# A change to a kernel

A Trainium2 kernel in raw Bass. Each change is traced through the code before it is run; then its result is given, and at the end why.

## The inputs

From the reference program:

~~~python
kernel_name = 'mk_prb_d1_jaxref_r8_8d8976'
~~~

The reference program's inputs, by name, type and shape:

~~~text
L0_attn_x: float32 [16, 256, 128]
L0_attn_Wq: float32 [1024, 128]
L0_attn_Wk: float32 [1024, 128]
L0_attn_Wv: float32 [1024, 128]
L0_attn_Wa: float32 [1024, 128]
L0_attn_ba: float32 [1024]
L0_attn_Wb: float32 [16, 128]
L0_attn_bb: float32 [16]
L0_attn_Wg: float32 [16, 128]
L0_attn_bg: float32 [16]
L0_attn_WaR: float32 [1024, 128]
L0_attn_baR: float32 [1024]
L0_attn_Wo: float32 [128, 1024]
L0_attn_ln_w: float32 [128]
L0_attn_ln_b: float32 [128]
L0_ffn_w1_w: float32 [512, 128]
L0_ffn_w1_s: float32 [512]
L0_ffn_w2_w: float32 [512, 128]
L0_ffn_w2_s: float32 [512]
L0_ffn_h1_w: float32 [512, 512]
L0_ffn_h1_s: float32 [512]
L0_ffn_h2_w: float32 [512, 512]
L0_ffn_h2_s: float32 [512]
L0_ffn_w3_w: float32 [128, 512]
L0_ffn_w3_s: float32 [128]
~~~

## The kernel

This version passes the check below. Parts that the changes do not touch are left out, as marked.

~~~python
import math
from contextlib import ExitStack
import numpy as np
import concourse.bass as bass
from concourse import mybir
F32 = mybir.dt.float32
I32 = mybir.dt.int32
ALU = mybir.AluOpType
ACT = mybir.ActivationFunctionType
AX = mybir.AxisListType
P = 128
B, T, DM = 16, 256, 128
H, DH = 16, 64
DI = H * DH
HID = 512
NBLK = B * T // P
QD = H // 4
NQ = B * QD
LAST = NQ - 1
C = 64
NCH = T // C
SUB = 32
MID = SUB // 2 - 1
BASE = 16
NM = 2 * NCH * 2
RING = 4
EPS = 1e-5
NORM_MIN2 = 1e-24
NORM_SHIFT = 20
EXP_MAX = 180.0
FFN_TOK = 512
GROUPS = B * T // FFN_TOK
LANE_STEPS = 2 * (BASE - 1) + 1
OPS = 6
LANE_W = BASE * SUB
LANE_RUN = LANE_W - BASE
WCOLS = 5 * 256
KF_S, QF_S, KP_S, KF_R, QF_R = range(5)
M_ID, M_BD, M_TRI, M_Z0, M_Z1 = 0, 128, 256, 448, 480
NCONST = 512
SEMAPHORES = {
    "ld_const": "constants loaded", "ld_x0": "x of the first group loaded", "ld_x": "x of the other groups loaded",
    "ld_up": "weights and scales of FFN's first layer loaded", "ld_h1": "those of the second", "ld_h2": "those of the third", "ld_w3": "those of the last",
    "ld_small": "norm's affine, beta's, gamma's and the decays' biases, beta's and gamma's weights loaded",
    "dve_link": "VectorE's last step of the norms", "consts_set": "VectorE's small constants", "root_set": "ScalarE's first root",
    "stat_ready": "variances (first group, other groups, second norm)", "rstd_sq": "deviations", "xn_ready": "normed rows",
    "xnT_ps": "four norm tiles turned in PSUM", "xnT_sb": "they are in SBUF",
    "bg_ps": "beta's and gamma's products of 32 chunks", "bg_add": "their biases added", "bg_ready": "beta and gamma in place", "nba": "negated decay biases",
    "up_ps": "up and gate products of 128 hidden units", "silu_sb": "silu of the gate", "h1_sb": "hidden layer 1",
    "g1_ps": "products of layer 2", "g1_sb": "their gelu", "g2_ps": "products of layer 3", "g2_sb": "their gelu",
# ... lines 51 to 90 left out
def delta_rule_layer(nc, x, win, woT, wbg_in, bbg_in, nb_in, lnw, lnb,
                     w1T, w2T, h1T, h2T, w3T, s1, s2, sh1, sh2, s3, consts, out):
    ctx = ExitStack()
    with ctx:
        def sb(name, cols, dt=F32, rows=P):
            return ctx.enter_context(nc.sbuf_tensor(name, [rows, cols], dt))
        bank = [ctx.enter_context(nc.psum_tensor(f"bank{i}", [P, 512], F32)) for i in range(8)]
        s = {name: ctx.enter_context(nc.semaphore(name)) for name in SEMAPHORES}
# ... lines 99 to 108 left out
        def v3(ap, a):
            return ap.rearrange("p (a c) -> p a c", a=a)
        def v4(ap, a, b):
            return ap.rearrange("p (a b c) -> p a b c", a=a, b=b)
        block = ctx.enter_context(nc.Block())
        with ExitStack() as px:
            def sx(name, cols):
                return px.enter_context(nc.sbuf_tensor(name, [P, cols], F32))
# ... lines 117 to 119 left out
        def ring(name, n, cols):
            return [sb(f"{name}{i}", cols) for i in range(n)]
        AS = ring("AS", 3, NCH * 2 * 3 * C)
        AR = ring("AR", 3, NCH * 2 * 2 * C)
        rst = sb("rst", 2 * T)
        XF = sb("XF", NM * C)
        lane_x = sb("lane_x", LANE_W)
        lane_id = sb("lane_id", BASE * BASE)
        wt = sb("wt", WCOLS)
        wo = sb("wo", 2 * DM)
        ea = sb("ea", 4 * T)
        with ExitStack() as pa:
            def sa(name, cols):
                return pa.enter_context(nc.sbuf_tensor(name, [P, cols], F32))
            bsum = sa("bsum", 16 * NQ)
            xnT = sa("xnT", B * T)
            st = sa("st", 4 * NBLK)
            w1 = sa("w1", HID)
            w2 = sa("w2", HID)
            hw1 = sa("hw1", 4 * HID)
            hw2 = sa("hw2", 4 * HID)
            w3 = sa("w3", 4 * DM)
            sc = sa("sc", 16)
            s3b = sa("s3b", DM)
            silu = sa("silu", 4 * FFN_TOK)
            hA = sa("hA", 4 * FFN_TOK)
            hB = sa("hB", 4 * FFN_TOK)
            dn = sa("dn", FFN_TOK)
        with ExitStack() as pb:
            def sbb(name, cols, rows=P):
                return pb.enter_context(nc.sbuf_tensor(name, [rows, cols], F32))
            def ringb(name, n, cols):
                return [sbb(f"{name}{i}", cols) for i in range(n)]
            q = sbb("q", 2 * T)
            n2 = sbb("n2", 2 * T)
            kn = sbb("kn", 2 * T)
            ksq = kn
            ea1 = sbb("ea1", 2 * (T - C))
            dk = sbb("dk", 4 * T + 2 * T + NM)
            cum = sbb("cum", 4 * T)
            erel = sbb("erel", 4 * T)
            ek = sbb("ek", 4 * T + 2 * T + NM)
            efull = sbb("efull", 4 * (T - C))
            Kt = sbb("Kt", NM * 96)
            kend = sbb("kend", 4 * (T - C))
            kq = sbb("kq", 5 * 2 * T)
            KQF = ringb("KQF", RING, 5 * 2 * (T - C))
            dec = ringb("dec", RING, NM)
            vt = ringb("vt", RING, 2 * T)
            kendT = ringb("kendT", 3, 4 * (T - C))
            lane_n = sbb("lane_n", LANE_W)
            lane_t = sbb("lane_t", 64)
            Zf = ringb("Zf", 2, NM * C)
            P0 = dk
            Xc = sbb("Xc", NM * SUB)
            P1 = Xc
            Sst = ringb("Sst", 2, P)
            Rst = ringb("Rst", 2, P)
            wS = ringb("wS", 2, P)
            yS = ringb("yS", 2, P)
            wR = ringb("wR", 2, P)
            yR = ringb("yR", 2, P)
            rS = ringb("rS", 2, P)
            oS = sbb("oS", 2 * T)
        n_dram = nc.dram_tensor("n_dram", (2, 4, NM, SUB, SUB), F32).ap()
        x_dram = nc.dram_tensor("x_dram", (2, 4, NM, SUB, SUB), F32).ap()
        PA0, PA1, PR0, PR1, IV, SB, RB, OB = bank
        hd = [slice(h * DH, (h + 1) * DH) for h in range(2)]
        def kqf(n, kind, p, c):
            o = (kind * 2 + p) * (T - C) + (c - 1) * C
            return KQF[n % RING][:, o:o + C]
        def prod(n, y, c, p, kind):
            o = ((c * 2 + p) * (3 - y) + kind) * C
            return (AS, AR)[y][n % 3][:, o:o + C]
        def zf(n, y, c, p):
            m = y * 2 * NCH + c * 2 + p
            return Zf[n % 2][:, m * C:(m + 1) * C]
        def pc(t, p):
            return t[:, p * DH:(p + 1) * DH]
        def on(n):
            return 0 <= n <= LAST
        def need(eng, name, value):
            if value > 0:
                eng.wait_ge(s[name], value)
        @block.sync
        def _(sp):
            def tiles(t, lo, hi):
                return t[:, lo * DM:hi * DM].rearrange("p (n m) -> p n m", n=hi - lo), x[lo * P:hi * P, :].rearrange("(n p) m -> p n m", p=P)
            sp.dma_start(*tiles(xa, 0, 4)).then_inc(s["ld_x0"], 16)
            sp.dma_start(w1[:, :], w1T).then_inc(s["ld_up"], 16)
            sp.dma_start(sc[:, 0:4], s1).then_inc(s["ld_up"], 16)
            sp.dma_start(sc[:, 4:8], s2).then_inc(s["ld_up"], 16)
            sp.dma_start(v3(hw1[:, :], 4), h1T.rearrange("(k p) n -> p k n", p=P)).then_inc(s["ld_h1"], 16)
            sp.dma_start(sc[:, 8:12], sh1).then_inc(s["ld_h1"], 16)
            sp.dma_start(v3(hw2[:, :], 4), h2T.rearrange("(k p) n -> p k n", p=P)).then_inc(s["ld_h2"], 16)
            sp.dma_start(sc[:, 12:16], sh2).then_inc(s["ld_h2"], 16)
            sp.dma_start(v3(w3[:, :], 4), w3T.rearrange("(k p) n -> p k n", p=P)).then_inc(s["ld_w3"], 16)
            sp.dma_start(s3b[:, :], s3.partition_broadcast(P)).then_inc(s["ld_w3"], 16)
            sp.dma_start(lnp[:, 0:1], lnw).then_inc(s["ld_small"], 16)
            sp.dma_start(lnp[:, 1:2], lnb).then_inc(s["ld_small"], 16)
# ... lines 220 to 225 left out
            def load_weights(n):
                need(sp, "v_ps", n)
                sp.dma_start(wt[:, :], win[(n // B) * P:(n // B + 1) * P, :]).then_inc(s["w_loaded"], 16)
            def load_wo(n):
                need(sp, "out_ps", n)
                sp.dma_start(v3(wo[:, :], 2), woT[(n // B) * 2 * P:(n // B + 1) * 2 * P, :].rearrange("(p r) m -> r p m", p=2)).then_inc(s["wo_loaded"], 16)
# ... lines 232 to 264 left out
            def store(n):
                b = n % B
                need(sp, "acc_add", n + 1)
                sp.dma_start(out[b * T:(b + 1) * T, :].rearrange("(n p) m -> p n m", p=P), v3(acc[:, b * T:(b + 1) * T], 2)).then_inc(s["stored"], 16)
            def body(k):
                b = on(k + 2)
                if b:
                    blocks_out(k + 2, 0)
                    blocks_out(k + 2, 1)
                    lanes_in(k + 2)
                    lanes_out(k + 2)
                if on(k + 5) and (k + 5) % B == 0:
                    load_weights(k + 5)
                if on(k + 1) and (k + 1) % B == 0:
                    load_wo(k + 1)
                if on(k - 1) and k - 1 >= (QD - 1) * B:
                    store(k - 1)
# ... lines 282 to 286 left out
        def _(pe):
# ... lines 288 to 296 left out
            def turn_xn(gr):
                pe.wait_ge(s["xn_ready"], 1 if gr == 0 else 2)
                turn(gr, xc, gr)
            def turn_xh(gr):
                pe.wait_ge(s["xn_ready"], 3)
                turn(8 + gr, sq, gr)
            def beta_gamma(half):
                pe.wait_ge(s["xnT_sb"], 16)
                pe.wait_ge(s["ld_small"], 16 * 6)
                if half:
                    pe.wait_ge(s["bg_add"], 1)
                for n in range(half * 32, half * 32 + 32):
                    for h in range(2):
                        ins = pe.matmul(bank[7][hd[h], (n % 32) * 16:(n % 32 + 1) * 16], xhT[:, n * C:(n + 1) * C], wbg[:, h * H:(h + 1) * H], start=True, stop=True)
                ins.then_inc(s["bg_ps"], 1)
            def first_layer(g):
                if g == 0:
                    pe.wait_ge(s["ld_up"], 16 * 4)
                pe.wait_ge(s["xnT_sb"], g + 1)
                for o in range(4):
                    n = 4 * g + o
                    if n >= 2:
                        pe.wait_ge(s["h1_sb"], n - 1)
                    tok = xnT[:, g * FFN_TOK:(g + 1) * FFN_TOK]
                    pe.matmul(bank[2 * (o % 2)][:, :], w1[:, o * P:(o + 1) * P], tok, start=True, stop=True)
                    pe.matmul(bank[2 * (o % 2) + 1][:, :], w2[:, o * P:(o + 1) * P], tok, start=True, stop=True).then_inc(s["up_ps"], 1)
            def second_layer(g):
                if g == 0:
                    pe.wait_ge(s["ld_h1"], 16 * 2)
                for o in range(4):
                    if o < 2 and g:
                        pe.wait_ge(s["g2_sb"], 4 * g - 2 + o + 1)
                    if o >= 2:
                        pe.wait_ge(s["g1_sb"], 4 * g + o - 1)
                    for k in range(4):
                        if o == 0:
                            pe.wait_ge(s["h1_sb"], 4 * g + k + 1)
                        ins = pe.matmul(bank[4 + o % 2][:, :], hw1[:, k * HID + o * P:k * HID + (o + 1) * P], hA[:, k * FFN_TOK:(k + 1) * FFN_TOK], start=(k == 0), stop=(k == 3))
                    ins.then_inc(s["g1_ps"], 1)
            def third_layer(g):
                if g == 0:
                    pe.wait_ge(s["ld_h2"], 16 * 2)
                for o in range(4):
                    pe.wait_ge(s["g1_sb"], 4 * g + 3 + (o > 0))
                    if o >= 2:
                        pe.wait_ge(s["g2_sb"], 4 * g + o - 1)
                    for k in range(4):
                        if o == 0 and k == 3:
                            pe.wait_ge(s["g1_sb"], 4 * g + 4)
                        ins = pe.matmul(bank[4 + o % 2][:, :], hw2[:, k * HID + o * P:k * HID + (o + 1) * P], hB[:, k * FFN_TOK:(k + 1) * FFN_TOK], start=(k == 0), stop=(k == 3))
                    ins.then_inc(s["g2_ps"], 1)
            def last_layer(g):
                if g == 0:
                    pe.wait_ge(s["ld_w3"], 16 * 2)
                else:
                    pe.wait_ge(s["down_used"], g)
                for tb in range(4):
                    for k in range(4):
                        if tb == 0:
                            pe.wait_ge(s["g2_sb"], 4 * g + k + 1)
                        ins = pe.matmul(bank[6][:, tb * P:(tb + 1) * P], hA[:, k * FFN_TOK + tb * P:k * FFN_TOK + (tb + 1) * P], w3[:, k * DM:(k + 1) * DM], start=(k == 0), stop=(k == 3))
                ins.then_inc(s["down_ps"], 1)
            turn_xn(0)
            for g in range(GROUPS):
                first_layer(g)
                if 1 <= g <= 2:
                    turn_xn(3 * g - 1)
                elif 3 <= g <= 5:
                    turn_xh(3 * g - 9)
                elif g == 6:
                    beta_gamma(1)
                second_layer(g)
                if 1 <= g <= 2:
                    turn_xn(3 * g)
                elif 3 <= g <= 5:
                    turn_xh(3 * g - 8)
                third_layer(g)
                if g <= 2:
                    turn_xn(3 * g + 1)
                elif 3 <= g <= 4:
                    turn_xh(3 * g - 7)
                elif g == 5:
                    beta_gamma(0)
                last_layer(g)
            pe.wait_ge(s["ffn_added"], GROUPS)
            pe.wait_ge(s["bg_add"], 2)
            def xh(n):
                return xhT[:, (n % B) * T:(n % B + 1) * T]
            def wcol(kind, p):
                return wt[:, kind * 256 + p * P:kind * 256 + (p + 1) * P]
            def project_kq(n):
                need(pe, "w_loaded", (n // B + 1) * 16)
                need(pe, "kT_sb", 2 * (n - 1))
                need(pe, "kn", n)
                need(pe, "vt_sb", n)
                for p in range(2):
                    ins = pe.matmul(PA0[:, p * T:(p + 1) * T], wcol(1, p), xh(n), start=True, stop=True)
                ins.then_inc(s["k_ps"], 1)
                for p in range(2):
                    ins = pe.matmul(PA1[:, p * T:(p + 1) * T], wcol(0, p), xh(n), start=True, stop=True)
                ins.then_inc(s["q_ps"], 1)
            def project_a(n):
                need(pe, "q_sb", n + 1)
                for p in range(2):
                    ins = pe.matmul(PA1[:, p * T:(p + 1) * T], wcol(2, p), xh(n), start=True, stop=True)
                ins.then_inc(s["a_ps"], 1)
            def norms(n):
                need(pe, "k_sq", n + 1)
                need(pe, "er_sb", n + 1)
                pe.matmul(PA1[:, :], cst[:, M_BD:M_BD + P], ksq[:, :], start=True, stop=True).then_inc(s["n2_ps"], 1)
            def project_r(n):
                need(pe, "ea_sb", n + 1)
                for p in range(2):
                    ins = pe.matmul(PA1[:, p * T:(p + 1) * T], wcol(3, p), xh(n), start=True, stop=True)
                ins.then_inc(s["r_ps"], 1)
            def project_v(n):
                need(pe, "n2_cl", n + 1)
                for c in range(NCH):
                    for h in range(2):
                        ins = pe.matmul(PA1[hd[h], c * P:(c + 1) * P], xh(n)[:, c * C:(c + 1) * C], wt[:, 4 * 256 + h * P:4 * 256 + (h + 1) * P],
                                        start=True, stop=True)
                ins.then_inc(s["v_ps"], 1)
            def turn_kend(n):
                need(pe, "kend", n + 1)
                need(pe, "kn", min(n + 2, NQ))
                need(pe, "vt_sb", min(n + 2, NQ))
                for y in range(2):
                    for m in range(6):
                        for h in range(2):
                            ins = pe.matmul((PA0, PA1)[y][hd[h], m * DH:(m + 1) * DH], kend[hd[h], (y * 6 + m) * C:(y * 6 + m + 1) * C],
                                            ident[hd[h], hd[h]], start=True, stop=True)
                    ins.then_inc(s["kT_ps"], 1)
            def products(n, g):
                y, chunks = (0, (g,)) if g < NCH else (1, (2 * (g - NCH), 2 * (g - NCH) + 1))
                kinds, kq_first = (3, 0) if y == 0 else (2, 3)
                dst = (PR0, PR1)[g % 2]
                need(pe, "kp", n + 1)
                need(pe, "qq", n + 1)
                need(pe, "kdiag", n + 1)
                need(pe, "kfar", n + 1)
                need(pe, "pr_sb", OPS * n + g - 1)
                for ci, c in enumerate(chunks):
                    for p in range(2):
                        m = (y * 2 + p) * NCH + c
                        o = (ci * 2 + p) * kinds * C
                        for i in range(2):
                            for h in range(2):
                                rhs = v3(kq[hd[h], :], 5)[:, kq_first:kq_first + kinds, p * T + c * C + i * SUB:p * T + c * C + (i + 1) * SUB]
                                ins = pe.matmul(v3(dst[hd[h], o:o + kinds * C], kinds)[:, :, i * SUB:(i + 1) * SUB],
                                                Kt[hd[h], m * 96 + i * SUB:m * 96 + i * SUB + C], rhs, start=True, stop=True)
                ins.then_inc(s["pr_ps"], 1)
# ... lines 448 to 460 left out
            def level0_zd(n):
                need(pe, "p0_sb", n + 1)
                need(pe, "zt", n + 1)
                for m in range(NM):
                    for h in range(2):
                        ins = pe.matmul(IV[hd[h], m * SUB:(m + 1) * SUB], P0[hd[h], m * C:(m + 1) * C],
                                        v4(Zf[n % 2][hd[h], :], NM, 2)[:, m, :, BASE:], start=True, stop=True)
                ins.then_inc(s["zd0"], 1)
# ... lines 469 to 508 left out
            def s_s(n, c):
                need(pe, "sy_sb", 4 * n + c + 1)
                need(pe, "kT_sb", 2 * n + 2)
                for p in range(2):
                    for h in range(2):
                        o = (p * 3 + c) * C
                        ins = pe.matmul(SB[hd[h], 2 * P + p * DH:2 * P + (p + 1) * DH], kendT[n % 3][hd[h], o:o + C], pc(yS[c % 2], p)[hd[h], :],
                                        start=True, stop=True)
                ins.then_inc(s["ss_ps"], 1)
# ... lines 518 to 669 left out
                if d:
                    s_o(k, 0)
                    s_y(k, 1)
                if e:
                    project_out(k - 1)
                if d:
                    s_s(k, 1)
                if b:
                    products(k + 2, 5)
            for k in range(-3, LAST + 3):
                body(k)
        @block.vector
        def _(dve):
            chain = [0]
            def link(ins):
                chain[0] += 1
                ins.then_inc(s["dve_link"], 1)
                dve.wait_ge(s["dve_link"], chain[0])
            def norm(i, src, cen, tmp, dst, lo, hi):
                def n3(t):
                    return t[:, lo * DM:hi * DM].rearrange("p (n m) -> p n m", n=hi - lo)
                def bc(col):
                    return col.unsqueeze(2).to_broadcast([P, hi - lo, DM])
# ... lines 693 to 697 left out
                link(dve.tensor_reduce(var, n3(tmp), axis=AX.X, op=ALU.add))
                dve.tensor_scalar(var, var, 1.0 / DM, None, ALU.mult).then_inc(s["stat_ready"], 1)
                dve.wait_ge(s["rstd_sq"], i + 1)
                link(dve.reciprocal(rstd, std))
                dve.tensor_tensor(n3(dst), n3(cen), bc(rstd), ALU.mult).then_inc(s["xn_ready"], 1)
            def hidden(g):
                for o in range(4):
                    n = 4 * g + o
                    dve.wait_ge(s["silu_sb"], n + 1)
                    if g:
                        dve.wait_ge(s["down_ps"], g)
                    dve.scalar_tensor_tensor(out=hA[:, o * FFN_TOK:(o + 1) * FFN_TOK], in0=bank[2 * (o % 2) + 1][:, :], scalar=sc[:, 4 + o:5 + o],
                                             in1=silu[:, o * FFN_TOK:(o + 1) * FFN_TOK], op0=ALU.mult, op1=ALU.mult).then_inc(s["h1_sb"], 1)
            def add_bias(half):
                dve.wait_ge(s["ld_small"], 16 * 6)
                dve.wait_ge(s["bg_ps"], half + 1)
                dve.tensor_tensor(v3(bsum[:, half * 512:(half + 1) * 512], 32), v3(bank[7][:, :], 32),
                                  bbg[:, :].unsqueeze(1).to_broadcast([P, 32, 4 * QD]), ALU.add).then_inc(s["bg_add"], 1)
            def add_ffn(g):
                dve.wait_ge(s["ld_w3"], 16 * 2)
                dve.wait_ge(s["down_ps"], g + 1)
                dve.tensor_tensor(v3(dn[:, :], 4), v3(bank[6][:, :], 4), s3b[:, :].unsqueeze(1).to_broadcast([P, 4, DM]), ALU.mult).then_inc(s["down_used"], 1)
                dve.wait_ge(s["down_used"], g + 1)
                dve.wait_ge(s["acc_init"], 1)
                av = acc[:, g * FFN_TOK:(g + 1) * FFN_TOK]
                dve.tensor_tensor(av, av, dn[:, :], ALU.add).then_inc(s["ffn_added"], 1)
            dve.memset(small[:, 0:1], 1.0)
            dve.memset(small[:, 1:2], 0.5 * NORM_SHIFT * math.log(2.0))
# ... lines 726 to 729 left out
            for g in range(GROUPS):
# ... lines 731 to 735 left out
                    dve.tensor_tensor(acc[:, :], xa[:, :], xc[:, :], ALU.add).then_inc(s["acc_init"], 1)
                elif g == 1:
                    dve.wait_ge(s["acc_init"], 1)
                    norm(2, xc, sq, xa, sq, 0, NBLK)
                    dve.wait_ge(s["ld_small"], 16 * 6)
                    dve.tensor_scalar(nba[:, :], nba[:, :], -1.0, None, ALU.mult).then_inc(s["nba"], 1)
                elif g == 6:
                    add_bias(0)
                    add_bias(1)
                add_ffn(g)
            dve.wait_ge(s["ffn_added"], GROUPS)
            dve.wait_ge(s["bg_ready"], 1)
            dve.wait_ge(s["ready"], 1)
            cum_m = cum[:, :].rearrange("p (m i t) -> p m i t", m=NM, i=2)
            def clamp_s(n):
                need(dve, "ea_sb", n + 1)
                dve.tensor_scalar(ea[:, 0:2 * T], ea[:, 0:2 * T], EXP_MAX, None, ALU.min).then_inc(s["cl_s"], 1)
            def clamp_r(n):
                need(dve, "er_sb", n + 1)
                dve.tensor_scalar(ea[:, 2 * T:], ea[:, 2 * T:], EXP_MAX, None, ALU.min).then_inc(s["cl_r"], 1)
            def clamp_norms(n):
                need(dve, "n2_ps", n + 1)
                need(dve, "kn", n)
                dve.tensor_scalar(n2[:, :], PA1[:, :], NORM_MIN2, None, ALU.max).then_inc(s["n2_cl"], 1)
            def norm_k(n):
                need(dve, "rn_sb", n + 1)
                need(dve, "kfull", n)
                need(dve, "kfar", n)
                dve.tensor_tensor(kn[:, :], PA0[:, :], n2[:, :], ALU.mult).then_inc(s["kn"], 1)
            def running_sums(n, y):
                need(dve, ("ls_sb", "lr_sb")[y], n + 1)
                if y == 0:
                    need(dve, "e_full", n)
                    need(dve, "dfar", n)
                o = slice(y * 2 * T, (y + 1) * 2 * T)
                dve.tensor_tensor_scan(cum[:, o], rst[:, :], dk[:, o], 0.0, ALU.mult, ALU.add).then_inc(s["cum"], 1)
            def from_anchors(n):
                need(dve, "cum", 2 * n + 2)
                cv = cum[:, :].rearrange("p (g t) -> p g t", t=SUB)
                dve.tensor_tensor(dk[:, 0:4 * T].rearrange("p (g t) -> p g t", t=SUB), cv,
                                  cv[:, :, MID:MID + 1].to_broadcast([P, 2 * NM, SUB]), ALU.subtract).then_inc(s["dm"], 1)
            def both(t):
                return t[:, :].unsqueeze(1).to_broadcast([P, 2, 2 * T])
            def scale_blocks(n, y):
                need(dve, "pr_sb", OPS * n + (NCH, OPS)[y])
                nv = (AS, AR)[y][n % 3][:, :].rearrange("p (c r k t) -> p c r k t", c=NCH, r=2, t=C)[:, :, :, 0, :]
                bv = betas[:, n * NM + y * 8:n * NM + y * 8 + 8].rearrange("p (r c) -> p c r", r=2).unsqueeze(3).to_broadcast([P, NCH, 2, C])
                dve.tensor_tensor(nv, nv, bv, ALU.mult).then_inc(s["n_sb"], 1)
# ... lines 784 to 791 left out
            def operands_k(n):
                need(dve, "e_rel", n + 1)
                need(dve, "kn", n + 1)
                need(dve, "pr_ps", OPS * n)
                dve.tensor_tensor(v3(kq[:, :], 5)[:, 0:4:3, :], v3(erel[:, :], 2), both(kn), ALU.mult).then_inc(s["kk"], 1)
            def operands_q(n):
                need(dve, "e_rel", n + 1)
                need(dve, "q_sb", n + 1)
                need(dve, "pr_ps", OPS * n)
                dve.tensor_tensor(v3(kq[:, :], 5)[:, 1:5:3, :], v3(erel[:, :], 2), both(q), ALU.mult).then_inc(s["qq"], 1)
            def operands_prev(n):
                need(dve, "kk", n + 1)
                kv = v3(kq[:, :], 5)
                dve.scalar_tensor_tensor(out=kv[:, 2], in0=ea[:, 0:2 * T], scalar=1.0, in1=kv[:, 0], op0=ALU.add, op1=ALU.mult).then_inc(s["kp"], 1)
# ... lines 806 to 814 left out
            def turn_inverse(n):
                need(dve, "x_in", (n + 1) * 4 * 16)
                need(dve, "ry_ps", 4 * (n - 1))
                dve.transpose(Zf[n % 2][:, :], XF[:, :]).then_inc(s["zt"], 1)
            def level0(n):
                need(dve, "zd0", n + 1)
                need(dve, "zt", n + 1)
                mask = v3(cst[:, M_Z0:M_Z0 + SUB].bitcast(I32), 2).unsqueeze(1).to_broadcast([P, NM, 2, BASE])
                src = v4(IV[:, :], NM, 2)
                zv = Zf[n % 2][:, :].rearrange("p (m i e t) -> p m i e t", m=NM, i=2, e=2)[:, :, :, 1, :]
                dve.copy_predicated(zv, mask, src).then_inc(s["z0"], 1)
            def turn_level0(n):
                need(dve, "z0", n + 1)
                need(dve, "nx1", n)
                dve.transpose(v3(Xc[:, :], NM), v3(Zf[n % 2][:, :], NM)[:, :, 0:SUB]).then_inc(s["xc"], 1)
            def level1(n):
                need(dve, "zd1", n + 1)
                mask = cst[:, M_Z1:M_Z1 + SUB].bitcast(I32).unsqueeze(1).to_broadcast([P, NM, SUB])
                dve.copy_predicated(v3(Zf[n % 2][:, :], NM)[:, :, SUB:], mask, v3(IV[:, :], NM)).then_inc(s["z1"], 1)
            def s_right(n, c):
                need(dve, "sw_ps", 3 * n + c)
                dve.tensor_tensor(wS[c % 2][:, :], vt[n % RING][:, c * P:(c + 1) * P], SB[:, 0:P], ALU.subtract).then_inc(s["sw_sb"], 1)
# ... lines 837 to 847 left out
            def s_clip(n, c):
                need(dve, "sp_ps", 4 * n + c + 1)
                left = SB[:, 3 * P:4 * P]
                dve.tensor_tensor(left, vt[n % RING][:, c * P:(c + 1) * P], left, ALU.subtract).then_inc(s["sr_sub"], 1)
                need(dve, "sr_sub", 4 * n + c + 1)
                dve.tensor_scalar(rS[c % 2][:, :], left, 1.0, -1.0, ALU.min, ALU.max).then_inc(s["r_sb"], 1)
            def r_right(n, c):
                need(dve, "rw_ps", 3 * n + c)
                need(dve, "r_sb", 4 * n + c + 1)
                dve.tensor_tensor(wR[c % 2][:, :], rS[c % 2][:, :], RB[:, 0:P], ALU.subtract).then_inc(s["rw_sb"], 1)
            def r_state(n, c):
                need(dve, "rs_ps", 3 * n + c + 1)
                if c == 0:
                    dve.tensor_copy(Rst[1][:, :], RB[:, 2 * P:3 * P]).then_inc(s["rs_sb"], 1)
                else:
                    need(dve, "rs_sb", 3 * n + c)
                    need(dve, "e_full", n + 1)
                    for p in range(2):
                        o = (2 + p) * NCH + c
                        ins = dve.scalar_tensor_tensor(out=pc(Rst[(c + 1) % 2], p), in0=pc(Rst[c % 2], p), scalar=dec[n % RING][:, o:o + 1],
                                                       in1=RB[:, 2 * P + p * DH:2 * P + (p + 1) * DH], op0=ALU.mult, op1=ALU.add)
                    ins.then_inc(s["rs_sb"], 1)
            def s_solved(n, c):
                need(dve, "sy_ps", 4 * n + c + 1)
                bv = betas[:, n * NM + 0 + c:n * NM + 0 + c + 5:4]
                dve.tensor_tensor(v3(yS[c % 2][:, :], 2), v3(SB[:, P:2 * P], 2), bv.unsqueeze(2).to_broadcast([P, 2, DH]), ALU.mult).then_inc(s["sy_sb"], 1)
            def r_solved(n, c):
                need(dve, "ry_ps", 4 * n + c + 1)
                bv = betas[:, n * NM + 8 + c:n * NM + 8 + c + 5:4]
                dve.tensor_tensor(v3(yR[c % 2][:, :], 2), v3(RB[:, P:2 * P], 2), bv.unsqueeze(2).to_broadcast([P, 2, DH]), ALU.mult).then_inc(s["ry_sb"], 1)
            def add_out(n):
                need(dve, "out_ps", n + 1)
                need(dve, "acc_add", n)
                t = acc[:, (n % B) * T:(n % B + 1) * T]
                dve.tensor_tensor(t, t, IV[:, 0:T], ALU.add).then_inc(s["acc_add"], 1)
# ... lines 883 to 960 left out
                    clamp_r(k + 3)
                    clamp_norms(k + 3)
                if e:
                    s_solved(k - 1, 3)
                if a:
                    running_sums(k + 3, 0)
                    running_sums(k + 3, 1)
                if e:
                    r_state(k - 1, 2)
            for k in range(-3, LAST + 3):
                body(k)
        @block.gpsimd
        def _(pool):
            def far(n):
                need(pool, "cum", 2 * n + 2)
                need(pool, "e_k", n)
                cm = v3(cum[:, :], NM)
                anchor = cm[:, :, SUB + MID:SUB + MID + 1]
                pool.tensor_tensor(v3(dk[:, 4 * T:6 * T], NM), cm[:, :, 0:SUB], anchor.to_broadcast([P, NM, SUB]), ALU.subtract)
                pool.tensor_tensor(v3(dk[:, 6 * T:], NM), anchor, cm[:, :, C - 1:C], ALU.subtract).then_inc(s["dfar"], 1)
            def against_state(n):
# ... lines 982 to 987 left out
                ef = v4(efull[:, :], 2, 2)
                def late(t):
                    return v3(t[:, :], 2)[:, :, C:].unsqueeze(1).to_broadcast([P, 2, 2, T - C])
                pool.tensor_tensor(kv[:, KF_S:KF_R + 1:3], ef, late(kn), ALU.mult).then_inc(s["kf"], 1)
                pool.tensor_tensor(kv[:, QF_S:QF_R + 1:3], ef, late(q), ALU.mult)
                need(pool, "kf", n + 1)
                need(pool, "ea1", n + 1)
                pool.tensor_tensor(kv[:, KP_S], v3(ea1[:, :], 2), kv[:, KF_S], ALU.mult).then_inc(s["kfull"], 1)
            def far_half(n):
                need(pool, "e_k", n + 1)
                need(pool, "kn", n + 1)
                need(pool, "pr_ps", OPS * n)
                need(pool, "kend", n)
                pool.tensor_tensor(v4(Kt[:, :], 2, 8)[:, :, :, SUB:2 * SUB], v4(ek[:, 4 * T:6 * T], 2, 8),
                                   v3(kn[:, :], 8)[:, :, 0:SUB].unsqueeze(1).to_broadcast([P, 2, 8, SUB]), ALU.mult).then_inc(s["kfar"], 1)
            def small_inverses(n):
                L = P
# ... lines 1005 to 1009 left out
                for m in range(BASE - 1):
# ... lines 1011 to 1016 left out
                    pool.tensor_tensor(xv[:, m + 1:, 0:m + 1], xv[:, m + 1:, 0:m + 1], tv, ALU.subtract).then_inc(s["lane_step"], 1)
            def body(k):
                a, l = on(k + 3), on(k + 1)
                if l:
                    small_inverses(k + 1)
                if a:
                    far(k + 3)
                    against_state(k + 3)
                    far_half(k + 3)
# ... lines 1026 to 1030 left out
            pool.wait_ge(s["xnT_ps"], 16)
            for t in [lane_id, lane_x, XF]:
                pool.memset(t[:, :], 0.0)
            pool.drain().then_inc(s["zeroed"], 1)
            pool.wait_ge(s["zeroed"], 1)
            pool.memset(rst[:, 0:2 * T:C], 0.0)
            pool.memset(lane_id[:, 0:BASE * BASE:BASE + 1], 1.0)
            pool.drain().then_inc(s["ready"], 1)
            pool.wait_ge(s["ready"], 1)
            pool.wait_ge(s["ffn_added"], GROUPS)
            pool.wait_ge(s["bg_ready"], 1)
            for k in range(-3, LAST + 3):
                body(k)
        @block.scalar
        def _(act):
            act.dma_start(cst[:, :], consts).then_inc(s["ld_const"], 16)
            act.dma_start(w2[:, :], w2T).then_inc(s["ld_up"], 16)
            act.dma_start(xa[:, 4 * DM:].rearrange("p (n m) -> p n m", n=NBLK - 4), x[4 * P:, :].rearrange("(n p) m -> p n m", p=P)).then_inc(s["ld_x"], 16)
            act.wait_ge(s["consts_set"], 1)
            act.activation(small[:, 3:4], small[:, 2:3], ACT.Sqrt, bias=small[:, 2:3]).then_inc(s["root_set"], 1)
            def roots(i, lo, hi):
                act.wait_ge(s["stat_ready"], i + 1)
                act.activation(st[:, 2 * NBLK + lo:2 * NBLK + hi], st[:, NBLK + lo:NBLK + hi], ACT.Sqrt, bias=small[:, 2:3]).then_inc(s["rstd_sq"], 1)
            def keep_xn(gr):
                act.wait_ge(s["xnT_ps"], gr + 1)
                act.activation(xnT[:, gr * 512:(gr + 1) * 512], bank[7][:, :], ACT.Copy).then_inc(s["xnT_sb"], 1)
            def keep_xh(gr):
                act.wait_ge(s["ld_small"], 16 * 6)
                act.wait_ge(s["xnT_ps"], 8 + gr + 1)
                act.activation(xhT[:, gr * 512:(gr + 1) * 512], bank[7][:, :], ACT.Identity, scale=lnp[:, 0:1], bias=lnp[:, 1:2]).then_inc(s["xnT_sb"], 1)
            def squash(half):
                act.wait_ge(s["bg_add"], half + 1)
                src = bsum[:, half * 512:(half + 1) * 512].rearrange("p (b c g r) -> p g b c r", b=B // 2, c=NCH, g=QD)
                dst = betas[:, :].rearrange("p (g b r c) -> p g b c r", g=QD, b=B, r=4)
                for g in range(QD):
                    ins = act.activation(dst[:, g, half * (B // 2):(half + 1) * (B // 2)], src[:, g], ACT.Sigmoid)
                if half:
                    ins.then_inc(s["bg_ready"], 1)
            def silus(g):
                for o in range(4):
                    act.wait_ge(s["up_ps"], 4 * g + o + 1)
                    act.activation(silu[:, o * FFN_TOK:(o + 1) * FFN_TOK], bank[2 * (o % 2)][:, :], ACT.Silu, scale=sc[:, o:o + 1]).then_inc(s["silu_sb"], 1)
            def gelus(g, layer):
                for o in range(4):
                    act.wait_ge(s[("g1_ps", "g2_ps")[layer]], 4 * g + o + 1)
                    act.activation((hB, hA)[layer][:, o * FFN_TOK:(o + 1) * FFN_TOK], bank[4 + o % 2][:, :], ACT.Gelu,
                                   scale=sc[:, 8 + 4 * layer + o:9 + 4 * layer + o]).then_inc(s[("g1_sb", "g2_sb")[layer]], 1)
                    if g < 2 and layer == 1 and o == g:
                        roots(g + 1, *((4, NBLK) if g == 0 else (0, NBLK)))
            roots(0, 0, 4)
            keep_xn(0)
            act.wait_ge(s["ld_up"], 16 * 4)
            for g in range(GROUPS):
                silus(g)
                if 1 <= g <= 2:
                    keep_xn(3 * g - 1)
                elif 3 <= g <= 5:
                    keep_xh(3 * g - 9)
                if g == 0:
                    act.wait_ge(s["ld_h1"], 16 * 2)
                gelus(g, 0)
                if 1 <= g <= 2:
                    keep_xn(3 * g)
                elif 3 <= g <= 5:
                    keep_xh(3 * g - 8)
                elif g >= 6:
                    squash(g - 6)
                if g == 0:
                    act.wait_ge(s["ld_h2"], 16 * 2)
                gelus(g, 1)
                if g <= 2:
                    keep_xn(3 * g + 1)
                elif 3 <= g <= 4:
                    keep_xh(3 * g - 7)
            act.wait_ge(s["ffn_added"], GROUPS)
            act.wait_ge(s["ready"], 1)
            act.wait_ge(s["nba"], 1)
            def squares(n):
                need(act, "k_ps", n + 1)
                for name in ("kfull", "kfar", "kdiag", "kk"):
                    need(act, name, n)
                act.activation(ksq[:, :], PA0[:, :], ACT.Square).then_inc(s["k_sq"], 1)
            def copy_q(n):
                need(act, "q_ps", n + 1)
                need(act, "qq", n)
                need(act, "kfull", n)
                act.activation(q[:, :], PA1[:, :], ACT.Copy).then_inc(s["q_sb"], 1)
            def gate(n, y):
                need(act, ("a_ps", "r_ps")[y], n + 1)
                if y == 0:
                    need(act, "kp", n)
                    need(act, "kfull", n)
                for p in range(2):
                    col = (n // B) * 4 + y * 2 + p
                    ins = act.activation(ea[:, (y * 2 + p) * T:(y * 2 + p + 1) * T], PA1[:, p * T:(p + 1) * T], ACT.Exp, scale=-1.0, bias=nba[:, col:col + 1])
                ins.then_inc(s[("ea_sb", "er_sb")[y]], 1)
            def gate_inverse(n):
                need(act, "cl_s", n + 1)
                need(act, "kfull", n)
                act.activation(v3(ea1[:, :], 2), v3(ea[:, 0:2 * T], 2)[:, :, C:], ACT.Identity, bias=small[:, 0:1]).then_inc(s["ea1"], 1)
            def log_decay(n, y):
                need(act, ("cl_s", "cl_r")[y], n + 1)
                need(act, "zd0", n - 2)
                o = slice(y * 2 * T, (y + 1) * 2 * T)
                act.activation(dk[:, o], ea[:, o], ACT.Ln, bias=small[:, 0:1]).then_inc(s[("ls_sb", "lr_sb")[y]], 1)
            def norms(n):
                need(act, "n2_cl", n + 1)
                act.activation(n2[:, :], n2[:, :], ACT.Ln, scale=float(2 ** NORM_SHIFT)).then_inc(s["rn_ln"], 1)
                need(act, "rn_ln", n + 1)
                act.activation(n2[:, :], n2[:, :], ACT.Exp, scale=-0.5, bias=small[:, 1:2]).then_inc(s["rn_sb"], 1)
            def copy_v(n):
                need(act, "v_ps", n + 1)
                need(act, "sr_sub", 4 * (n - RING + 1))
                act.activation(vt[n % RING][:, :], PA1[:, :], ACT.Copy).then_inc(s["vt_sb"], 1)
            def from_begin(n):
                need(act, "cum", 2 * n + 2)
                need(act, "kfull", n)
                need(act, "ss_sb", 3 * (n - RING + 1))
                need(act, "rs_sb", 3 * (n - RING + 1))
                act.activation(dec[n % RING][:, :], v3(cum[:, :], NM)[:, :, C - 1], ACT.Exp, scale=-1.0)
                act.activation(v3(efull[:, :], 4), v3(cum[:, :], 4)[:, :, C:], ACT.Exp, scale=-1.0).then_inc(s["e_full"], 1)
            def from_anchor(n):
                need(act, "dm", n + 1)
                need(act, "kp", n)
                need(act, "qq", n)
                act.activation(erel[:, :], dk[:, 0:4 * T], ACT.Exp, scale=-1.0).then_inc(s["e_rel"], 1)
            def to_anchor(n):
                need(act, "dm", n + 1)
                need(act, "dfar", n + 1)
                need(act, "kdiag", n)
                need(act, "kend", n)
                act.activation(ek[:, :], dk[:, :], ACT.Exp).then_inc(s["e_k"], 1)
# ... lines 1163 to 1172 left out
            def copy_kend(n):
                need(act, "rs_ps", 3 * (n - 2))
                for y in range(2):
                    need(act, "kT_ps", 2 * n + y + 1)
                    act.activation(kendT[n % 3][:, y * 2 * (T - C):(y + 1) * 2 * (T - C)], (PA0, PA1)[y][:, 0:2 * (T - C)], ACT.Copy).then_inc(s["kT_sb"], 1)
            def level0(n):
                need(act, "nx0", n + 1)
                need(act, "e_k", min(n + 3, NQ))
                need(act, "e_rel", min(n + 3, NQ))
                act.activation(v4(P0[:, 0:NM * C], NM, 2)[:, :, :, 0:BASE], v4(IV[:, :], NM, 2), ACT.Copy, scale=-1.0).then_inc(s["p0_sb"], 1)
            def level1(n):
                need(act, "nx1", n + 1)
                act.activation(P1[:, :], IV[:, :], ACT.Copy, scale=-1.0).then_inc(s["p1_sb"], 1)
            def copy_out(n):
                need(act, "o_ps", n + 1)
                need(act, "out_ps", n)
                act.activation(oS[:, :].rearrange("p (r c t) -> p c r t", r=2, c=NCH), v4(OB[:, :], NCH, 2), ACT.Copy).then_inc(s["o_sb"], 1)
            def body(k):
                a, b, l, d, e, f = on(k + 3), on(k + 2), on(k + 1), on(k), on(k - 1), on(k - 2)
                if b:
                    log_decay(k + 2, 0)
                    log_decay(k + 2, 1)
                if e:
                    level1(k - 1)
                if b:
                    norms(k + 2)
                if f:
                    copy_out(k - 2)
                if b:
                    copy_v(k + 2)
                    from_begin(k + 2)
                if l:
                    to_end(k + 1)
                if b:
                    from_anchor(k + 2)
                    gate_inverse(k + 2)
                if l:
                    copy_kend(k + 1)
                if b:
                    to_anchor(k + 2)
                if a:
                    copy_q(k + 3)
                if d:
                    level0(k)
                if a:
                    gate(k + 3, 0)
                    squares(k + 3)
                    gate(k + 3, 1)
            for k in range(-3, LAST + 3):
                body(k)
def kernel(**inputs):
    import concourse.bacc as _bacc
    from concourse import mybir as _mybir
    from concourse.bass_utils import run_bass_kernel_spmd as _run
    a = {k.removeprefix("L0_"): np.asarray(w) for k, w in inputs.items()}
    arrays = {
        "x": a["attn_x"].reshape(B * T, DM),
        "win": np.concatenate(
            [a[f"attn_{w}"].reshape(QD, 4 * DH, DM).transpose(0, 2, 1) for w in ("Wq", "Wk", "Wa", "WaR")]
            + [a["attn_Wv"].reshape(QD, 2, 2, DH, DM).transpose(0, 4, 2, 1, 3).reshape(QD, DM, 4 * DH)], axis=2).reshape(QD * DM, WCOLS),
        "woT": a["attn_Wo"].T,
        "wbg": np.stack([a["attn_Wb"], a["attn_Wg"]]).reshape(2, QD, 2, 2, DM).transpose(4, 3, 1, 0, 2).reshape(DM, 2 * H),
        "bbg": np.stack([a["attn_bb"], a["attn_bg"]]).reshape(2, QD, 2, 2).transpose(3, 1, 0, 2).reshape(2, 4 * QD),
        "nb": np.stack([a["attn_ba"].reshape(QD, 2, P), a["attn_baR"].reshape(QD, 2, P)], axis=1).transpose(3, 0, 1, 2).reshape(P, 4 * QD),
        "lnw": a["attn_ln_w"].reshape(DM, 1), "lnb": a["attn_ln_b"].reshape(DM, 1),
        "w1T": a["ffn_w1_w"].T, "w2T": a["ffn_w2_w"].T, "h1T": a["ffn_h1_w"].T, "h2T": a["ffn_h2_w"].T,
        "w3T": a["ffn_w3_w"].T,
        **{n: a[k].reshape(HID // P, P).T for n, k in (("s1", "ffn_w1_s"), ("s2", "ffn_w2_s"), ("sh1", "ffn_h1_s"), ("sh2", "ffn_h2_s"))},
        "s3": a["ffn_w3_s"],
        "consts": constant_tiles().reshape(P, NCONST),
    }
    nc = _bacc.Bacc("TRN2", target_bir_lowering=False, num_devices=1)
    feed, args = {}, []
    for name, w in arrays.items():
        w = np.ascontiguousarray(w)
        feed[f"in_{name}"] = w
        args.append(nc.dram_tensor(f"in_{name}", w.shape, _mybir.dt.from_np(w.dtype), kind="ExternalInput").ap())
    out = nc.dram_tensor("out_y", (B * T, DM), F32, kind="ExternalOutput").ap()
    delta_rule_layer(nc, *args, out)
    r = _run(nc, [feed], core_ids=[0])
    return r.results[0]["out_y"].reshape(B, T, DM)
~~~

## The check

Each version is built for the chip and then run in the instruction-level simulator with its race detector on. The run must end, and the outputs must be finite and agree with the reference within bounds. A version can fail by a data race, a semaphore race, a deadlock, NaN or inf, wrong values, a read of memory that it has not written, or a refusal by the build. The simulator fills memory that was never written with NaN and refuses most reads of bytes that still belong to an earlier tile. The race detector takes semaphore waits and drains, with what follows from them, as order. Queue order serves between TensorE's matmuls and transposes, except in the row-tile case below; on another engine it does not order a compute instruction's write after an earlier compute instruction's read, whatever the distance. It also counts as data races, when nothing orders them, two engines on one PSUM bank and 32-partition quadrant, reads included; two matmuls from different row tiles of one tiling mode into one bank and quadrant; and two Pool instructions in which different Q7 cores both read or both write the same 16 partitions, the cores being counted from each operand's start partition. A wait on an engine's compute instruction covers its earlier compute instructions. Most reads of SBUF or PSUM bytes last written under another tensor's name are refused, padding included.

## Change 1, to the kernel above

~~~diff
--- before.py
+++ after.py
@@ -38,6 +38,7 @@
 KF_S, QF_S, KP_S, KF_R, QF_R = range(5)
 M_ID, M_BD, M_TRI, M_Z0, M_Z1 = 0, 128, 256, 448, 480
 NCONST = 512
+LATE_COLS = 2 * 10 * (T - C) + 2 * T + 3 * 4 * (T - C) + 2 * NM * C + NM * SUB + 14 * P + 2 * T
 SEMAPHORES = {
     "ld_const": "constants loaded", "ld_x0": "x of the first group loaded", "ld_x": "x of the other groups loaded",
     "ld_up": "weights and scales of FFN's first layer loaded", "ld_h1": "those of the second", "ld_h2": "those of the third", "ld_w3": "those of the last",
@@ -131,25 +132,42 @@
         with ExitStack() as pa:
             def sa(name, cols):
                 return pa.enter_context(nc.sbuf_tensor(name, [P, cols], F32))
-            bsum = sa("bsum", 16 * NQ)
-            xnT = sa("xnT", B * T)
-            st = sa("st", 4 * NBLK)
-            w1 = sa("w1", HID)
-            w2 = sa("w2", HID)
             hw1 = sa("hw1", 4 * HID)
             hw2 = sa("hw2", 4 * HID)
             w3 = sa("w3", 4 * DM)
-            sc = sa("sc", 16)
-            s3b = sa("s3b", DM)
-            silu = sa("silu", 4 * FFN_TOK)
             hA = sa("hA", 4 * FFN_TOK)
             hB = sa("hB", 4 * FFN_TOK)
             dn = sa("dn", FFN_TOK)
+            s3b = sa("s3b", DM)
+            sc = sa("sc", 16)
+            w1 = sa("w1", HID)
+            w2 = sa("w2", HID)
+            st = sa("st", 4 * NBLK)
+            behind = sa("behind", LATE_COLS - (8 * HID + 4 * DM + 9 * FFN_TOK + DM + 16 + 2 * HID + 4 * NBLK))
+            bsum = sa("bsum", 16 * NQ)
+            xnT = sa("xnT", B * T)
+            silu = sa("silu", 4 * FFN_TOK)
         with ExitStack() as pb:
             def sbb(name, cols, rows=P):
                 return pb.enter_context(nc.sbuf_tensor(name, [rows, cols], F32))
             def ringb(name, n, cols):
                 return [sbb(f"{name}{i}", cols) for i in range(n)]
+            KQF_late = [sbb(f"KQF{i}", 10 * (T - C)) for i in (2, 3)]
+            vt_late = [sbb("vt3", 2 * T)]
+            kendT = ringb("kendT", 3, 4 * (T - C))
+            Zf = ringb("Zf", 2, NM * C)
+            Xc = sbb("Xc", NM * SUB)
+            P1 = Xc
+            Sst = ringb("Sst", 2, P)
+            Rst = ringb("Rst", 2, P)
+            wS = ringb("wS", 2, P)
+            yS = ringb("yS", 2, P)
+            wR = ringb("wR", 2, P)
+            yR = ringb("yR", 2, P)
+            rS = ringb("rS", 2, P)
+            oS = sbb("oS", 2 * T)
+            KQF = ringb("KQF", 2, 10 * (T - C)) + KQF_late
+            vt = ringb("vt", 3, 2 * T) + vt_late
             q = sbb("q", 2 * T)
             n2 = sbb("n2", 2 * T)
             kn = sbb("kn", 2 * T)
@@ -163,24 +181,10 @@
             Kt = sbb("Kt", NM * 96)
             kend = sbb("kend", 4 * (T - C))
             kq = sbb("kq", 5 * 2 * T)
-            KQF = ringb("KQF", RING, 5 * 2 * (T - C))
             dec = ringb("dec", RING, NM)
-            vt = ringb("vt", RING, 2 * T)
-            kendT = ringb("kendT", 3, 4 * (T - C))
             lane_n = sbb("lane_n", LANE_W)
             lane_t = sbb("lane_t", 64)
-            Zf = ringb("Zf", 2, NM * C)
             P0 = dk
-            Xc = sbb("Xc", NM * SUB)
-            P1 = Xc
-            Sst = ringb("Sst", 2, P)
-            Rst = ringb("Rst", 2, P)
-            wS = ringb("wS", 2, P)
-            yS = ringb("yS", 2, P)
-            wR = ringb("wR", 2, P)
-            yR = ringb("yR", 2, P)
-            rS = ringb("rS", 2, P)
-            oS = sbb("oS", 2 * T)
         n_dram = nc.dram_tensor("n_dram", (2, 4, NM, SUB, SUB), F32).ap()
         x_dram = nc.dram_tensor("x_dram", (2, 4, NM, SUB, SUB), F32).ap()
         PA0, PA1, PR0, PR1, IV, SB, RB, OB = bank
@@ -359,6 +363,8 @@
             turn_xn(0)
             for g in range(GROUPS):
                 first_layer(g)
+                if g == GROUPS - 1:
+                    break
                 if 1 <= g <= 2:
                     turn_xn(3 * g - 1)
                 elif 3 <= g <= 5:
@@ -378,8 +384,24 @@
                 elif g == 5:
                     beta_gamma(0)
                 last_layer(g)
-            pe.wait_ge(s["ffn_added"], GROUPS)
+            pe.wait_ge(s["h1_sb"], 4 * GROUPS)
             pe.wait_ge(s["bg_add"], 2)
+            pe.wait_ge(s["down_used"], GROUPS - 1)
+            def late_second(o):
+                for k in range(4):
+                    ins = pe.matmul(bank[4 + o][:, :], hw1[:, k * HID + o * P:k * HID + (o + 1) * P], hA[:, k * FFN_TOK:(k + 1) * FFN_TOK], start=(k == 0), stop=(k == 3))
+                ins.then_inc(s["g1_ps"], 1)
+            def late_third(o):
+                pe.wait_ge(s["g1_sb"], 4 * GROUPS)
+                for k in range(4):
+                    ins = pe.matmul(bank[4 + o][:, :], hw2[:, k * HID + o * P:k * HID + (o + 1) * P], hB[:, k * FFN_TOK:(k + 1) * FFN_TOK], start=(k == 0), stop=(k == 3))
+                ins.then_inc(s["g2_ps"], 1)
+            def late_last(tb):
+                pe.wait_ge(s["g2_sb"], 4 * GROUPS)
+                for k in range(4):
+                    ins = pe.matmul(bank[6][:, tb * P:(tb + 1) * P], hA[:, k * FFN_TOK + tb * P:k * FFN_TOK + (tb + 1) * P], w3[:, k * DM:(k + 1) * DM], start=(k == 0), stop=(k == 3))
+                if tb == 3:
+                    ins.then_inc(s["down_ps"], 1)
             def xh(n):
                 return xhT[:, (n % B) * T:(n % B + 1) * T]
             def wcol(kind, p):
@@ -676,7 +698,23 @@
                     s_s(k, 1)
                 if b:
                     products(k + 2, 5)
-            for k in range(-3, LAST + 3):
+            for n, late in ((0, late_second), (1, late_third), (2, late_last)):
+                if n == 2:
+                    turn_kend(0)
+                project_kq(n)
+                late(0)
+                project_a(n)
+                late(1)
+                project_r(n)
+                late(2)
+                norms(n)
+                late(3)
+                project_v(n)
+                if n:
+                    for g in range(OPS):
+                        products(n - 1, g)
+            pe.wait_ge(s["ffn_added"], GROUPS)
+            for k in range(0, LAST + 3):
                 body(k)
         @block.vector
         def _(dve):
@@ -742,8 +780,9 @@
                 elif g == 6:
                     add_bias(0)
                     add_bias(1)
-                add_ffn(g)
-            dve.wait_ge(s["ffn_added"], GROUPS)
+                if g < GROUPS - 1:
+                    add_ffn(g)
+            dve.wait_ge(s["h1_sb"], 4 * GROUPS)
             dve.wait_ge(s["bg_ready"], 1)
             dve.wait_ge(s["ready"], 1)
             cum_m = cum[:, :].rearrange("p (m i t) -> p m i t", m=NM, i=2)
@@ -967,7 +1006,11 @@
                     running_sums(k + 3, 1)
                 if e:
                     r_state(k - 1, 2)
-            for k in range(-3, LAST + 3):
+            for k in range(-3, 0):
+                body(k)
+            add_ffn(GROUPS - 1)
+            dve.wait_ge(s["ffn_added"], GROUPS)
+            for k in range(0, LAST + 3):
                 body(k)
         @block.gpsimd
         def _(pool):
@@ -1037,9 +1080,11 @@
             pool.memset(lane_id[:, 0:BASE * BASE:BASE + 1], 1.0)
             pool.drain().then_inc(s["ready"], 1)
             pool.wait_ge(s["ready"], 1)
-            pool.wait_ge(s["ffn_added"], GROUPS)
+            pool.wait_ge(s["h1_sb"], 4 * GROUPS)
             pool.wait_ge(s["bg_ready"], 1)
             for k in range(-3, LAST + 3):
+                if k == -1:
+                    pool.wait_ge(s["ffn_added"], GROUPS)
                 body(k)
         @block.scalar
         def _(act):
@@ -1088,13 +1133,16 @@
                     keep_xh(3 * g - 9)
                 if g == 0:
                     act.wait_ge(s["ld_h1"], 16 * 2)
+                if g == GROUPS - 1:
+                    squash(1)
+                    break
                 gelus(g, 0)
                 if 1 <= g <= 2:
                     keep_xn(3 * g)
                 elif 3 <= g <= 5:
                     keep_xh(3 * g - 8)
-                elif g >= 6:
-                    squash(g - 6)
+                elif g == 6:
+                    squash(0)
                 if g == 0:
                     act.wait_ge(s["ld_h2"], 16 * 2)
                 gelus(g, 1)
@@ -1102,9 +1150,14 @@
                     keep_xn(3 * g + 1)
                 elif 3 <= g <= 4:
                     keep_xh(3 * g - 7)
-            act.wait_ge(s["ffn_added"], GROUPS)
+            act.wait_ge(s["h1_sb"], 4 * GROUPS)
             act.wait_ge(s["ready"], 1)
             act.wait_ge(s["nba"], 1)
+            def late_gelus(layer):
+                for o in range(4):
+                    act.wait_ge(s[("g1_ps", "g2_ps")[layer]], 4 * (GROUPS - 1) + o + 1)
+                    act.activation((hB, hA)[layer][:, o * FFN_TOK:(o + 1) * FFN_TOK], bank[4 + o][:, :], ACT.Gelu,
+                                   scale=sc[:, 8 + 4 * layer + o:9 + 4 * layer + o]).then_inc(s[("g1_sb", "g2_sb")[layer]], 1)
             def squares(n):
                 need(act, "k_ps", n + 1)
                 for name in ("kfull", "kfar", "kdiag", "kk"):
@@ -1218,7 +1271,13 @@
                     gate(k + 3, 0)
                     squares(k + 3)
                     gate(k + 3, 1)
-            for k in range(-3, LAST + 3):
+            body(-3)
+            late_gelus(0)
+            body(-2)
+            late_gelus(1)
+            body(-1)
+            act.wait_ge(s["ffn_added"], GROUPS)
+            for k in range(0, LAST + 3):
                 body(k)
 def kernel(**inputs):
     import concourse.bacc as _bacc
~~~

### Trace

1. The diff, hunk by hunk.
 - `LATE_COLS`: a new column count.
 - Scopes `pa` and `pb`: the SBUF tensors are reordered, a pad `behind` is added, and `KQF` and `vt` become joined lists.
 - TensorE FFN loop: it breaks after `first_layer(7)`. The closing wait moves from `ffn_added` to `h1_sb`, `bg_add` and `down_used`. `late_second`, `late_third` and `late_last` use banks 4 to 7 and `g1_ps`, `g2_ps`, `down_ps`.
 - TensorE prologue: bodies -3 to -1 are replaced by a written-out loop over n = 0, 1, 2, then a wait on `ffn_added`.
 - VectorE: `add_ffn(7)` moves behind body(-1).
 - Pool: the `ffn_added` wait moves to just before body(-1).
 - ScalarE: `squash(1)` moves and the loop breaks; `late_gelus` come after body(-3) and body(-2); the `ffn_added` wait moves behind body(-1).

2. Sizes. NM = 16, T - C = 192, NQ = 64. `LATE_COLS` = 3840 + 512 + 2304 + 2048 + 512 + 1792 + 512 = 11520. The part of `pa` before `behind` is 4096 + 512 + 4608 + 128 + 16 + 1024 + 128 = 10512, so `behind` has 1008 columns. The late part of `pb`, from `KQF2` through `oS`, also sums to 11520. All of `pa` is 18688 columns, below `pb`, which holds the same tensors as before; space does not grow.

3. Column maps from the scopes' common start.
 - `pa`: `hw1` 0-2048, `hw2` 2048-4096, `w3` 4096-4608, `hA` 4608-6656, `hB` 6656-8704, `dn` 8704-9216, `s3b` 9216-9344, `sc` 9344-9360, `w1` and `w2` to 10384, `st` to 10512, `behind` to 11520, `bsum` to 12544, `xnT` to 16640, `silu` to 18688.
 - `pb`: `KQF2` 0-1920, `KQF3` 1920-3840, `vt3` 3840-4352, `kendT0` 4352-5120, `kendT1` to 5888, `kendT2` to 6656, `Zf` to 8704, `Xc` to 9216, small states to 11008, `oS` to 11520, then `KQF0`, `KQF1`, `vt0` to `vt2`, `q`, `n2`, `kn`, `ea1` and the rest.

4. Do the early `pb` tensors hit live FFN data? `KQF0` and what follows lie over `bsum`, `xnT`, `silu`. The last reader of `xnT` is `first_layer(7)` and of `silu` is `hidden(7)`; both precede `h1_sb` 32, for which all four engines wait. `bsum` is last read by `squash(1)`, which raises `bg_ready`; VectorE and Pool wait for that, and ScalarE issued the squash itself. ScalarE's first write there is `copy_q(0)` into `q` (16896-17408), over `silu` and not over `bsum`. That placement holds.

5. PSUM in the late layers. `late_second(o)` writes bank 4 + o. Bank 6 was last read by `add_ffn(6)`, covered by `down_used` >= 7; bank 7 by the bias adds, covered by `bg_add` >= 2. Banks 4 and 5 were last read by the gelus of g = 6, for which `last_layer(6)` waited through `g2_sb` 28. `late_third` waits for `g1_sb` 32 and `late_last` for `g2_sb` 32, so each rewritten bank has been read. Banks 0 and 1 go to the projections after `h1_sb` 32, and `products` uses banks 2 and 3, free by the same wait.

6. Does the new order cycle? `late_gelus(0)` follows body(-3) on ScalarE and needs `late_second(3)`, which sits behind `norms(0)`; that needs `k_sq` 1 and `er_sb` 1, both from body(-3). `project_kq(1)` needs `kn` 1 and `vt_sb` 1, which come from ScalarE's `norms(0)` and `copy_v(0)` in body(-2), past `late_gelus(0)`. `late_gelus(1)` needs `late_third(3)`, behind `norms(1)`, whose `er_sb` 2 is in body(-2). No cycle shows in the printed lines. VectorE's and Pool's bodies are only partly printed, and nothing is concluded about the hidden lines.

7. Which late `pb` tensors are written before the FFN's last group has finished? ScalarE's `ffn_added` wait stands behind body(-1). At k = -1, b = on(1), l = on(0) and a = on(2) hold. Under `if l:` the body calls `copy_kend(k + 1)`, that is `copy_kend(0)`. It writes `kendT[n % 3]` = `kendT0`: y = 0 fills columns 4352-4736, y = 1 fills 4736-5120. By step 3 these are the last 256 columns of `w3` (k = 2, 3) and the first 512 columns of `hA` (k = 0). Has `late_last`, the last reader of both, already run?

8. Tracing that on TensorE at n = 2. The order is `turn_kend(0)`, `project_kq(2)`, `late(0)`, `project_a(2)`, `late(1)`, and so on. `turn_kend(0)` raises `kT_ps` to 2, which is all that `copy_kend(0)` asks for besides `need(act, "rs_ps", 3 * (n - 2))`, negative and so skipped. `project_kq(2)` then does `need(pe, "kT_sb", 2 * (n - 1))`, a wait for `kT_sb` >= 2, and both increments come from `copy_kend(0)`. The first `late_last` matmul therefore cannot issue until `kendT0` has been written in full. The semaphore chain forces the overwrite before the read.

9. Could `hA` be refilled in between? Its last writer is `late_gelus(1)`, issued on ScalarE between body(-2) and body(-1), ahead of `copy_kend(0)`. Nothing printed writes `hA` or `w3` afterwards; `w3` is loaded once by the sync queue at the start. `late_last(0)` then reads `hA[:, 0:128]` for k = 0, columns 4608-4736, now last written as `kendT0`. For k = 2 and 3 it reads `w3[:, 256:512]`, also under `kendT0`. This is a read of bytes last written under another tensor's name.

10. Might it be reported first as a race? The earlier readers are ordered before the write: `late_second` read `hA` before `g1_ps` 32, and `last_layer(6)` read `w3` before `down_ps` 7, which `hidden(7)` waited for ahead of `h1_sb` 32. The later read in `late_last` is ordered after the write by `kT_sb`. Both sides are ordered. The Trainium skill says an instruction's semaphore update fires on its completion, so `kT_sb` 2 means the write has landed.

11. Other late tensors. `KQF2` is written by Pool's `against_state(2)` in body(-1), behind Pool's own `ffn_added` wait, so `hw1` and `hw2` are safe there. `vt3` is first written by `copy_v(3)` in body(1), behind ScalarE's wait. The VectorE calls of body(-1) that might touch `Zf` or the states are left out.

12. Weighing. Banks, semaphores and the early tensors hold in the printed lines. `kendT`, placed among the late tensors though its slot 0 is filled in body(-1), lies over `w3` and `hA` and is certainly written before `late_last` reads them. The forecast is a refused read of bytes that belong to another tensor, at `late_last(0)` on every schedule.

Verdict before the run: it reads memory that it has not written, or goes out of bounds (chance of passing: 4 in 100).

### Result

The version read memory that it had not written, or went out of bounds.

~~~text
RuntimeError: Attempt to read data for sbuf tensor hA (id: 34) accessed memory that's potentially conflicting with
  - kendT0 (line 152, 
~~~

## Trying a fix

Steps 7 to 9 found it: the message names `hA` (id 34) as read and `kendT0` (line 152, where it is cut) as conflicting. `kendT0` needs columns dead by body(-1): `behind` holds 1008, and `rS` plus `oS`, 768 columns like `kendT0`, can trade places with it.

~~~diff
--- before.py
+++ after.py
@@ -155,5 +155,7 @@
             KQF_late = [sbb(f"KQF{i}", 10 * (T - C)) for i in (2, 3)]
             vt_late = [sbb("vt3", 2 * T)]
-            kendT = ringb("kendT", 3, 4 * (T - C))
+            rS = ringb("rS", 2, P)
+            oS = sbb("oS", 2 * T)
+            kendT_late = [sbb(f"kendT{i}", 4 * (T - C)) for i in (1, 2)]
             Zf = ringb("Zf", 2, NM * C)
             Xc = sbb("Xc", NM * SUB)
@@ -165,6 +167,5 @@
             wR = ringb("wR", 2, P)
             yR = ringb("yR", 2, P)
-            rS = ringb("rS", 2, P)
-            oS = sbb("oS", 2 * T)
+            kendT = [sbb("kendT0", 4 * (T - C))] + kendT_late
             KQF = ringb("KQF", 2, 10 * (T - C)) + KQF_late
             vt = ringb("vt", 3, 2 * T) + vt_late
~~~

`kendT0` moves to columns 10752-11520, inside the untouched `behind`; all other late tensors except `rS` and `oS` stay put, and the total is unchanged. `rS` waits for `sp_ps`, which TensorE's printed prologue does not raise before `ffn_added`; `oS` is written in body(2). Both therefore follow `late_last`. The remaining risk is a second fault behind the refused read, likely in the left-out lines of body(-1). A pass is expected. Chance of passing: 82 in 100.

The patched version deadlocked.

~~~text
DeadlockException: Deadlock detected!
simulate(): machine quiescent with 38 timeline(s) still parked — deadlock:
  Core 0: DVE waits for ACT, ACT waits for DVE.
  Core 0: DVE is stuck at I-35751 (EventSemaphore, just before kernel.py:811): ls_sb (Sem148) is 2 and must be >= 3. ACT I-49936 (Activation, kernel.py:1189) would add 1, but comes 2 instructions after I-49935, where ACT is stuck; 61 more instructions would add to it.
  Cor
~~~

### A second try, on top of the first

The refused read of `hA` is gone, and a deadlock that it hid now shows. The message, cut after two engines, has VectorE waiting for `ls_sb` >= 3 at 2. That is `running_sums(2, 0)`, next to last in VectorE's body(-1). Its increment comes from `log_decay(2, 0)`, which opens ScalarE's body(0), behind the change's wait for `ffn_added` 8. The eighth increment comes from `add_ffn(7)`, which the change put after VectorE's body(-1): a cycle. Step 6 looked for cycles only through the late gelus. ScalarE must issue both `log_decay(2, y)` before that wait. They read `ea` and write `dk`, past column 18688 and so clear of the FFN's tensors. `copy_kend(1)`, which fills `kendT1` over live columns, stays behind the wait.

~~~diff
--- before.py
+++ after.py
@@ -1247,4 +1247,6 @@
                     log_decay(k + 2, 0)
                     log_decay(k + 2, 1)
+                if k == 0:
+                    act.wait_ge(s["ffn_added"], GROUPS)
                 if e:
                     level1(k - 1)
@@ -1278,5 +1280,4 @@
             late_gelus(1)
             body(-1)
-            act.wait_ge(s["ffn_added"], GROUPS)
             for k in range(0, LAST + 3):
                 body(k)
~~~

`log_decay(2, y)` then needs only `cl_s` 3 and `cl_r` 3, raised before `running_sums` in VectorE's body(-1), so VectorE reaches `add_ffn(7)`. Its `down_ps` 8 needs nothing later: `late(3)` follows `norms(2)` on TensorE, and `clamp_norms(2)` has already passed `n2_ps` 3. The write to `dk` stays ordered after `to_anchor(1)` through `ea_sb` 3 and `cl_s` 3. No space changes. A third fault in left-out lines remains possible, but a pass is likely. Chance of passing: 85 in 100.

The patched version passed the check.

The run confirms both edits together: the read stays mended and the cycle is open; the patched version was not run on a chip. The patch cures both faults and drops no wait or overlap. Correction: "ScalarE must issue both" is too strong; the code suggests `add_ffn(7)` ahead of `running_sums(2, 0)` as another mend. That `cl_s` 3 comes before `running_sums` rests on left-out lines, but the first kernel's pass bears it out: there too VectorE's `running_sums(2, 0)` waits, through `log_decay(2, 0)`, for the `cl_s` 3 that VectorE's own `clamp_s(2)` raises.

## Why change 1 failed

The checker's rule, that most reads of SBUF or PSUM bytes last written under another tensor's name are refused, decides the refusal. In the kernel before change 1 ScalarE waited for `ffn_added` before any body, after every read of `hA` and `w3`.

The second fault falls under the rule that the run must end. An engine issues its stream in order, so the increment that a wait needs must not stand, on its own engine, behind anything that needs an instruction issued after that wait. Before the change `add_ffn(7)` stood ahead of all of VectorE's bodies, so ScalarE's wait for `ffn_added` never hung on a body.

A chip would be harmed: block k = 0 of `hA` and k = 2, 3 of `w3` really are overwritten, so the last layer's products for the last 512 tokens are wrong. Change 1 alone would not end there either, since its cycle of waits lies in the program.

The trace in hindsight. Steps 7 to 9 decided the refusal, and the sums of step 2 recount: 11520, 10512, 1008 and 18688. Step 6 is false where it says "No cycle shows in the printed lines": `running_sums(2, 0)`, `log_decay(2, 0)`, ScalarE's moved wait and VectorE's moved `add_ffn(7)` are all printed. Step 12's "Banks, semaphores and the early tensors hold in the printed lines" falls with it as far as the semaphores go. Another false detail in step 6 is "`kn` 1 and `vt_sb` 1, which come from ScalarE's `norms(0)` and `copy_v(0)`": `kn` is raised by VectorE's `norm_k(0)`, which waits for `rn_sb` from ScalarE's `norms(0)`. Step 10's order holds. The first try looked for a second fault in left-out lines; it lay in printed ones. The patched version passed, so the left-out parts of VectorE's and Pool's bodies hide no further fault that the check finds.

To carry over. When a tail of one phase is delayed into the next phase and the two share an SBUF area, list the first write of each slot of each overlaid buffer and see that waits put it behind the delayed reads and writes of the same bytes. Then take each wait that moved, or whose increment moved, and ask whether the engine that must satisfy it first needs, directly or through other engines, anything issued behind that wait.
